# A change to a kernel

A Trainium2 kernel in raw Bass. Each change is traced through the code before it is run; then its result is given, and at the end why.

## The inputs

The reference program's inputs, by name, type and shape:

~~~text
x: float32 [4, 512, 128]
ctx_1024: float32 [4, 32, 128]
mask_SxS2_bk0: bool [512, 32]
g_xattn: float32 [2]
g_ffn: float32 [2]
L0_xattn_Wq: float32 [128, 128]
L0_xattn_Wkv: float32 [128, 256]
L0_ffn_Wr: float32 [8, 128]
L0_ffn_Wqkv: float32 [8, 128, 384]
L0_ffn_Wo: float32 [8, 128, 128]
L1_xattn_Wq: float32 [128, 128]
L1_xattn_Wk: float32 [128, 128]
L1_xattn_Wv: float32 [128, 128]
L1_xattn_Wo: float32 [128, 128]
L1_ffn_ln_gamma: float32 [128]
L1_ffn_ln_beta: float32 [128]
L1_ffn_router_w: float32 [8, 128]
L1_ffn_gate_up_w: float32 [8, 768, 128]
L1_ffn_down_w: float32 [8, 128, 384]
L1_ffn_shared_gate_up_w: float32 [256, 128]
L1_ffn_shared_down_w: float32 [128, 128]
~~~

## The kernel

This version passes the check below. Parts that the changes do not touch are left out, as marked.

~~~python
from contextlib import ExitStack
import numpy as np
import concourse.bass as bass
from concourse import mybir
F32 = mybir.dt.float32
F16 = mybir.dt.float16
BF16 = mybir.dt.bfloat16
I32 = mybir.dt.int32
U32 = mybir.dt.uint32
ALU = mybir.AluOpType
ACT = mybir.ActivationFunctionType
AX = mybir.AxisListType
ds = bass.ds
P = 128
B, S, D = 4, 512, 128
T = S // P
NT = B * T
KC = 32
E = 8
J = S // E
H = 16
HD = D // H
HC = P // KC
NC = H // HC
NROT = 64
FF = 384
FC = FF // P
NF = 2 * FC
WS = 256.0
REG = B * S + P
TILES = 40
TTAB = TILES + 8
PAY_W = D + 3
LN_EPS = 1e-5
TOPV = -3.0e38
NQ = 2 * D + D + 1
W_QK = 0
W_GU = W_QK + E * 2 * D
W_DN = W_GU + E * 2 * FF
W_SG = W_DN + E * FC * D
W_SD = W_SG + 2 * D
W_END = W_SD + D
CH = 512
CHUNKS = -(-W_END // CH)
SH = 2
EARLY = 12
WLOAD = 4
WRING = 3 * WLOAD
NX = E * B // 2
A_EVERY = 3
A_PE = {"xt": 6, "scores": 8, "et": 10, "mix": 12, "xt2": 21, "logits": 22}
A_ACT = {"norm": 2, "xt_out": 3, "exp": 6, "et_out": 7, "norm2": 15, "xt2_out": 18, "high": 61}
A_DVE = {"stats": -23, "shift": 13, "sum": 13, "add": 18, "logits_out": 41}
A_POOL = {"rstd": -44, "rstd2": 11, "low": 28}
X_EVERY = 3
X_PE = {"project": 0, "turn": 6, "scores": 6.5, "et": 11, "mix": 14}
X_ACT = {"rows": 2, "turn_out": 4.5, "exp": 6, "et_out": 10.5, "high": 15}
X_DVE = {"rotate": 0, "max": 6, "scale": 7, "low": 16}
C_EVERY = 1
C_PE = {"scatter": -5.2, "keys": -5.1, "xt": 0.5, "scores": 1.6, "et": 3, "pv": 4, "ot": 5.5, "w": 6, "turn": 9.1,
        "logits": 10.5, "rank": 11.4}
C_ACT = {"chunk": -4.9, "norm": 1.1, "keys_out": 1.2, "xt_out": 1.8, "exp": 3.2, "e1t": 4.5, "ont": 6.5, "norm2": 8,
         "high": 8.6, "turn_out": 10.8, "exp_logits": 11.4}
C_DVE = {"residual": -4.8, "shift": 1.9, "over_sum": 4.4, "add": 6.3, "affine": 7.6, "low": 8.9,
         "shift_logits": 10.4, "route": 10.9, "slots": 12}
C_POOL = {"rstd": -9.7, "low": -5.3, "rstd2": -4.2, "send": 1.8, "send2": 5.4}
C_ID, C_HM, C_HR, C_S, C_S128, C_EREG, C_I8, C_P8, C_2T = 0, 128, 144, 160, 208, 256, 264, 272, 280
C_END = C_2T + NT
G_ID, G_IOTA, G_TRIG, G_COMB, G_TRI, G_ONE = 0, 128, 192, 704, 832, 960
G_END = 1088
def skewed(n, every, at):
    return [(stage, i) for _, i, stage in sorted((every * i + slot, i, stage) for stage, slot in at.items() for i in range(n))]
def build(nc, x_in, ctx_in, mask_in, gx_in, gf_in, wq0_in, wkv0_in, wr0_in, wv0_in, wo0_in, wk1_in,
          wq1_in, wv1_in, wo1_in, gamma_in, beta_in, router_in, wbig_in, c32_in, c16_in, cbf_in,
          pad_in, out):
    disp = nc.dram_tensor("dispatched_rows", ((E + 1) * REG, PAY_W), F32).ap()
    ytok = nc.dram_tensor("expert_rows", (2 * B * S + TILES * P + 1, D), F32).ap()
    x_v = x_in.rearrange("b (t p) d -> p (b t) d", p=P)
    out_v = out.rearrange("b (t p) d -> p (b t) d", p=P)
    ytok_v = ytok[0:2 * B * S, :].rearrange("(n p k) d -> p n (k d)", p=P, k=2)
    with ExitStack() as ctx:
        def sb(name, shape, dt=F32):
            return ctx.enter_context(nc.sbuf_tensor(name, shape, dt))
        def sem(name):
            return ctx.enter_context(nc.semaphore(name))
        bank = [ctx.enter_context(nc.psum_tensor(f"bank{i}", [P, 512], F32)) for i in range(8)]
        x = sb("x", [P, NT, D])
        c32 = sb("c32", [P, C_END])
# ... lines 89 to 91 left out
        ident16 = c16[:, G_ID:G_ID + P]
# ... lines 93 to 137 left out
        pay = region_t[:, :].rearrange("p (n w) -> p n w", w=PAY_W)
# ... lines 139 to 176 left out
        xf = region_x[:, :].bitcast(F32)
# ... lines 178 to 192 left out
        ef = sb("expert_of", [P, T, 2])
# ... lines 194 to 206 left out
        te = sb("tile_expert", [P, TTAB])
        tb = sb("tiles_before", [P, TTAB])
        trow = sb("tile_row", [P, TTAB])
        trow_i = sb("tile_row_i", [P, TTAB], I32)
        tw = sb("tile_window", [P, TILES // 4, 8])
        tpack = sb("tile_pack", [P, TILES // 4])
        te_i = sb("tile_pack_i", [P, TILES // 4], I32)
        padr = sb("pad_row_i", [P, E], I32)
        onee = sb("ones_e", [P, E])
        padt = sb("pad_rows", [P, PAY_W])
        hs = region_w[:, 0:4 * CH].rearrange("p (r n) -> p r n", r=4)
        hsp = region_k[:, 0:2, :].bitcast(F16)
        xd = sb("slot_rows", [P, 4, PAY_W])
        dbase = sb("slot_dest_base", [P, 1])
        dall = sb("slot_dest_of", [P, TILES])
        dst = sb("slot_dest", [P, 4], I32)
        xdt = sb("slot_rows_t", [P, 2, 2 * P], F16)
        sil = region_w[:, 0:2 * FF].rearrange("p (r n) -> p r n", r=2)
        hid = region_w[:, 2 * FF:4 * FF].rearrange("p (r n) -> p r n", r=2)
        hsplit = region_k[:, 0:2, 0:FF].bitcast(F16)
        hidt = xf[:, 0:2 * FF].bitcast(F16).rearrange("p (r n) -> p r n", r=2)
        xt_ps = bank[4][:, 0:P].bitcast(F16)
        ht_ps = bank[5][:, 0:FF].bitcast(F16)
        yv = region_k[:, 2, :].rearrange("p (r n) -> p r n", r=4)
        x_loaded = [sem(f"x_loaded{b}") for b in range(B)]
        ctx_loaded = sem("ctx_loaded")
# ... lines 233 to 350 left out
        sh_down = sem("sh_down")
        sh_added = sem("sh_added")
        rows_loaded = [sem(f"rows_loaded{r}") for r in range(4)]
        dest_ready = sem("dest_ready")
        dest_base = sem("dest_base")
        rows_turned = sem("rows_turned")
        rows_turned_out = sem("rows_turned_out")
        gate_up_made = sem("gate_up_made")
        silu_done = sem("silu_done")
        hidden_done = sem("hidden_done")
        hidden_high = sem("hidden_high")
        hidden_turned = sem("hidden_turned")
        hidden_turned_out = sem("hidden_turned_out")
        hidden_low = sem("hidden_low")
        down_made = sem("down_made")
        rows_ready = sem("rows_ready")
        rows_sent = [sem(f"rows_sent{r}") for r in range(4)]
# ... lines 368 to 371 left out
        def wait(eng, s, v):
            if not isinstance(v, int) or v > 0:
                eng.wait_ge(s, v)
        block = ctx.enter_context(nc.Block())
        @block.sync
        def _(eng):
# ... lines 378 to 408 left out
            for e in range(E):
                row = eng.value_load(padr[0:1, e:e + 1], min_val=0, max_val=E * REG)
                eng.dma_start(disp[ds(row, P), :], padt[:, :]).then_inc(padded, 16)
            eng.wait_ge(padded, 16 * (E + 2))
            eng.wait_ge(sent, 16 * 2 * NT)
            eng.wait_ge(tiles, 2)
            def load_slots(s, r):
                wait(eng, rows_turned, s - 3)
                wait(eng, dest_ready, s - 3)
                row = eng.value_load(trow_i[0:1, ds(s, 1)], min_val=0, max_val=E * REG)
                eng.dma_start(xd[:, r, :], disp[ds(row, P), :]).then_inc(rows_loaded[r], 16)
            for r in range(4):
                load_slots(r, r)
            with eng.Fori(1, TILES // 4) as i:
                for r in range(4):
                    load_slots(4 * i + r, r)
            for r in range(4):
                eng.wait_ge(rows_sent[r], 16 * (TILES // 4))
            for b in (0, B - 1, *range(1, B - 1)):
                eng.dma_start(yk[:, b * T:(b + 1) * T, :], ytok_v[:, b * T:(b + 1) * T, :]).then_inc(x_loaded[b], 16)
            for b in range(B):
# ... lines 430 to 436 left out
        def _(act):
            act.dma_start(c32[:, :], c32_in).then_inc(c32_loaded, 16)
            nc.scalar.preload_act_table(ACT.Exp)
            act.wait_ge(k0_made, 1)
# ... lines 441 to 446 left out
            def normalise(b, ready, done):
                act.wait_ge(ready, b + 1)
                for t in range(b * T, (b + 1) * T):
                    last = act.activation(xh[:, t, :], x[:, t, :], ACT.Identity, bias=nmr[:, t:t + 1],
                                          scale=rstd[:, t:t + 1])
                last.then_inc(done, 1)
            def split_high(i):
                if i % WLOAD == 0:
                    act.wait_ge(w_loaded[i // WLOAD], 16)
                n = min(CH, W_END - i * CH)
                r = slice(i % WRING * CH, i % WRING * CH + n)
                act.activation(wf[:, r], wf[:, r], ACT.Copy, scale=WS).then_inc(a_link, 1)
                act.wait_ge(a_link, i + 1)
                act.activation(wh[:, i * CH:i * CH + n], wf[:, r], ACT.Copy).then_inc(w_high_done, 1)
# ... lines 461 to 532 left out
            for stage, t in skewed(NT, C_EVERY, C_ACT):
# ... lines 534 to 567 left out
                elif stage == "exp_logits" and t % T == T - 1:
                    act.wait_ge(route_shifted, b + 1)
                    act.activation(prob[:, b * T:(b + 1) * T, :], prob[:, b * T:(b + 1) * T, :], ACT.Exp,
                                   scale=1.0 / WS).then_inc(route_exp, 1)
            act.wait_ge(top2_difference, 1)
            act.activation(gexp[:, :], gexp[:, :], ACT.Exp).then_inc(top2_exp, 1)
            nc.scalar.preload_act_table(ACT.Silu)
            def shared_act(b0, b1):
                for b in range(b0, b1 + 1):
                    if b > b0:
                        act.wait_ge(sh_hidden, b)
                        act.activation(hsp[:, (b - 1) % 2, 0:S], hs[:, 2 + (b - 1) % 2, :], ACT.Copy).then_inc(sh_high, 1)
                    if b < b1:
                        act.wait_ge(sh_gate_up, 2 * b + 1)
                        wait(act, sh_hidden, b - 1)
                        act.activation(hs[:, b % 2, :], bank[2 * (b % 2)][:, :], ACT.Silu, scale=1.0 / WS).then_inc(sh_silu, 1)
            shared_act(0, SH)
            def step_act(s, u):
                static = isinstance(s, int)
                if not static or 0 <= s + 2 < TILES:
                    act.wait_ge(hidden_done, s + 3)
                    wait(act, hidden_turned, s + 1)
                    act.activation(hsplit[:, u % 2, 0:FF], hid[:, u % 2, :], ACT.Copy).then_inc(hidden_high, 1)
                if not static or 0 <= s + 3 < TILES:
                    act.wait_ge(gate_up_made, s + 4)
                    wait(act, hidden_done, s + 2)
                    v = (u + 3) % 2
                    act.activation(sil[:, v, :], bank[2 * v][:, 0:FF], ACT.Silu, scale=1.0 / WS).then_inc(silu_done, 1)
                if not static or 0 <= s + 1 < TILES:
                    act.wait_ge(hidden_turned, s + 2)
                    wait(act, down_made, s)
                    act.activation(hidt[:, (u + 1) % 2, :], ht_ps, ACT.Copy).then_inc(hidden_turned_out, 1)
            for s in range(-4, 8):
                step_act(s, s % 4)
            with act.Fori(2, TILES // 4 - 1) as i:
                for u in range(4):
                    step_act(4 * i + u, u)
            for s in range(TILES - 4, TILES + 1):
                step_act(s, s % 4)
            act.wait_ge(hidden_low, TILES)
            act.wait_ge(down_made, TILES)
            shared_act(SH, B)
            act.wait_ge(gates_done, 1)
# ... lines 611 to 617 left out
        def _(pool):
            links = [0]
            def link(ins):
                links[0] += 1
                ins.then_inc(g_link, 1)
                pool.wait_ge(g_link, links[0])
            def bcp(ap, n):
                p, a = ap.shape
                return ap.rearrange("p (a o) -> p a o", o=1).to_broadcast((p, a, n))
            link(pool.memset(mhalf[:, :], -0.5))
            def rstd_of(b, ready, done):
                n = slice(b * T, (b + 1) * T)
                pool.wait_ge(ready, b + 1)
                pool.tensor_scalar(nmr[:, n], mv[:, n, 0], -1.0, 0.0, ALU.mult, ALU.add)
                link(pool.tensor_scalar(ve[:, n], mv[:, n, 1], LN_EPS, 1.0, ALU.add, ALU.mult))
                link(pool.tensor_tensor(rstd[:, n], ve[:, n], mhalf[:, n], ALU.pow))
                pool.tensor_tensor(nmr[:, n], nmr[:, n], rstd[:, n], ALU.mult).then_inc(done, 1)
            def split_low(i):
                pool.wait_ge(w_high_done, i + 1)
                n = min(CH, W_END - i * CH)
                r = slice(i % WRING * CH, i % WRING * CH + n)
                c = slice(i * CH, i * CH + n)
                pool.tensor_tensor(wl[:, c], wf[:, r], wh[:, c], ALU.subtract).then_inc(w_low_done, 1)
# ... lines 641 to 673 left out
            def send_rows(b, tiles_of_b):
                for t in tiles_of_b:
                    for c in range(2):
                        pool.indirect_dma_start(disp, bass.IndirectOffsetOnAxis(slot[:, b * T + t, c:c + 1].bitcast(U32), 0),
                                                pay[:, b * T + t, :], None).then_inc(sent, 16)
            for stage, t in skewed(NT, C_EVERY, C_POOL):
                b = t // T
# ... lines 681 to 690 left out
                    send_rows(b, range(T // 2))
                elif stage == "send2" and t % T == T - 1:
                    send_rows(b, range(T // 2, T))
            due = pool.alloc_register("tiles_due")
            pool.reg_mov(due, 1)
            with pool.Fori(0, TILES // 4):
                for r in range(4):
                    pool.wait_ge(rows_ready, due)
                    pool.reg_add(due, due, 1)
                    pool.indirect_dma_start(ytok, bass.IndirectOffsetOnAxis(dst[:, r:r + 1].bitcast(U32), 0),
                                            yv[:, r, :], None).then_inc(rows_sent[r], 16)
            pool.wait_ge(sh_added, B)
            n = slice((B - 1) * T, NT)
            for c in range(2):
# ... lines 705 to 709 left out
        def _(dve):
            links = [0]
            def link(ins):
                links[0] += 1
                ins.then_inc(v_link, 1)
                dve.wait_ge(v_link, links[0])
            def norm_stats(b, done):
                for t in range(b * T, (b + 1) * T):
                    last = dve.bn_stats(st[:, t, :], x[:, t, :])
                link(last)
                for t in range(b * T, (b + 1) * T):
                    last = dve.bn_aggr(mv[:, t, :], st[:, t, :])
                last.then_inc(done, 1)
            def bc(ap, n):
                p, a = ap.shape
                return ap.rearrange("p (a o) -> p a o", o=1).to_broadcast((p, a, n))
# ... lines 726 to 787 left out
                    def table(c0, w):
                        return tab[:, e:e + 1, h, c0:c0 + w].to_broadcast((P, 2, w))
# ... lines 790 to 818 left out
            for stage, t in skewed(NT, C_EVERY, C_DVE):
# ... lines 820 to 868 left out
                elif stage == "route" and t % T == T - 1:
# ... lines 870 to 874 left out
                        last = dve.max_index(ridx[:, u, :], rtop[:, b * T + u, :], prob[:, b * T + u, :])
                    link(last)
                    link(dve.tensor_copy(ef[:, :, :], ridx[:, :, 0:2]))
                    dve.tensor_copy(pay[:, n, D + 1], ef[:, :, 0])
                    link(dve.tensor_tensor(oh[:, :, :, :].rearrange("p t c e -> p (t c) e"),
                                           c32[:, C_I8:C_I8 + E].rearrange("p (a e) -> p a e", a=1).to_broadcast((P, 2 * T, E)),
                                           bc(ef[:, :, :].rearrange("p t c -> p (t c)"), E), ALU.is_equal))
# ... lines 882 to 900 left out
            link(dve.tensor_copy(cnt[:, :], bank[6][:, 0:E]))
            dve.tensor_tensor(padr[:, :], cnt[:, :], c32[:, C_EREG:C_EREG + E], ALU.add).then_inc(tiles, 1)
            link(dve.tensor_scalar(cnti[:, :], cnt[:, :], float(P - 1), None, ALU.add))
            link(dve.tensor_scalar(cnti[:, :], cnti[:, :], 7, None, ALU.logical_shift_right))
            link(dve.tensor_copy(ntil[:, :], cnti[:, :]))
            link(dve.tensor_tensor_scan(ncum[:, :], onee[:, :], ntil[:, :], 0.0, ALU.mult, ALU.add))
            def over_tiles(v):
                return v.rearrange("p (a e) -> p a e", a=1).to_broadcast((P, TTAB, E))
# ... lines 909 to 913 left out
            link(dve.scalar_tensor_tensor(trow[:, :], te[:, :], float(REG), trow[:, :], ALU.mult, ALU.add))
            dve.tensor_scalar(trow_i[:, :], trow[:, :], float(E * REG), None, ALU.min).then_inc(tiles, 1)
            for h in range(2):
                last = dve.tensor_scalar(tw[:, :, 4 * h:4 * h + 4],
                                         te[:, 4 * h:4 * h + TILES].rearrange("p (i j) -> p i j", j=4),
                                         float(E - 1), None, ALU.min)
            link(last)
            link(dve.tensor_tensor(tw[:, :, :], tw[:, :, :],
                                   c32[:, C_P8:C_P8 + 8].rearrange("p (a j) -> p a j", a=1).to_broadcast((P, TILES // 4, 8)),
                                   ALU.mult))
            link(dve.tensor_reduce(tpack[:, :], tw[:, :, :], AX.X, ALU.add))
            dve.tensor_copy(te_i[:, :], tpack[:, :]).then_inc(tiles, 1)
            def shared_dve(b0, b1):
                for b in range(b0, b1 + 2):
                    if b0 + 2 <= b:
                        c = b - 2
                        xf32 = x[:, c * T:(c + 1) * T, :].rearrange("p t d -> p (t d)")
                        dve.wait_ge(sh_down, c + 1)
                        dve.scalar_tensor_tensor(xf32, bank[4 + c % 2][:, :], tgw[:, :], xf32, ALU.mult, ALU.add).then_inc(sh_added, 1)
                    if b0 + 1 <= b <= b1:
                        c = b - 1
                        dve.wait_ge(sh_high, b)
                        dve.tensor_tensor(hsp[:, c % 2, S:2 * S], hs[:, 2 + c % 2, :], hsp[:, c % 2, 0:S], ALU.subtract).then_inc(sh_low, 1)
                    if b < b1:
                        dve.wait_ge(sh_silu, b + 1)
                        dve.wait_ge(sh_gate_up, 2 * b + 2)
                        wait(dve, sh_low, b - 1)
                        dve.scalar_tensor_tensor(hs[:, 2 + b % 2, :], bank[2 * (b % 2) + 1][:, :], 1.0 / WS, hs[:, b % 2, :],
                                                 ALU.mult, ALU.mult).then_inc(sh_hidden, 1)
            shared_dve(0, SH)
            def step_dve(s, u):
                static = isinstance(s, int)
                if not static or 0 <= s + 4 < TILES:
                    dve.wait_ge(rows_loaded[u], (s + 4 - u) * 4 + 16)
                    wait(dve, dest_ready, s + 4)
                    dve.scalar_tensor_tensor(dbase[:, :], xd[:, u, D + 2:D + 3], c32[:, ds(C_S128 + s + 4, 1)],
                                             xd[:, u, D:D + 1], ALU.mult, ALU.add).then_inc(dest_base, 1)
                if not static or 0 <= s - 1 < TILES:
                    r = (u - 1) % 4
                    dve.wait_ge(down_made, s)
                    if not static or s - 1 >= 4:
                        dve.wait_ge(rows_sent[r], (s - 1 - r) * 4)
                    dve.tensor_scalar(yv[:, r, :], bank[6 + r % 2][:, 0:D], 1.0 / WS, None, ALU.mult)
                    dve.wait_ge(dest_ready, s)
                    dve.tensor_copy(dst[:, r:r + 1], dall[:, ds(s - 1, 1)]).then_inc(rows_ready, 1)
                if not static or 0 <= s + 4 < TILES:
                    dve.wait_ge(rows_turned, s + 5)
                    wait(dve, gate_up_made, s + 3)
                    dve.tensor_copy(xdt[:, u % 2, :], xt_ps).then_inc(rows_turned_out, 1)
                if not static or 0 <= s + 2 < TILES:
                    dve.wait_ge(hidden_high, s + 3)
                    dve.tensor_tensor(hsplit[:, u % 2, FF:2 * FF], hid[:, u % 2, :], hsplit[:, u % 2, 0:FF],
                                      ALU.subtract).then_inc(hidden_low, 1)
                if not static or 0 <= s + 4 < TILES:
                    dve.wait_ge(dest_base, s + 5)
                    dve.scalar_tensor_tensor(dall[:, ds(s + 4, 1)], xd[:, u, D + 1:D + 2], te[:, ds(s + 4, 1)],
                                             dbase[:, :], ALU.not_equal, ALU.add).then_inc(dest_ready, 1)
                if not static or 0 <= s + 3 < TILES:
                    v = (u + 3) % 2
                    dve.wait_ge(silu_done, s + 4)
                    dve.scalar_tensor_tensor(hid[:, v, :], bank[2 * v + 1][:, 0:FF], 1.0 / WS, sil[:, v, :],
                                             ALU.mult, ALU.mult).then_inc(hidden_done, 1)
            for s in range(-4, 8):
                step_dve(s, s % 4)
            with dve.Fori(2, TILES // 4 - 1) as i:
                for u in range(4):
                    step_dve(4 * i + u, u)
            for s in range(TILES - 4, TILES + 1):
                step_dve(s, s % 4)
            dve.wait_ge(top2_exp, 1)
            link(dve.tensor_scalar(gden[:, :], gexp[:, :], 1.0, None, ALU.add))
# ... lines 985 to 999 left out
        def _(pe):
            def mm(o, l, r, start=True, stop=True):
                return pe.matmul(o, l, r, start=start, stop=stop)
# ... lines 1003 to 1231 left out
            def shared_pe(b0, b1):
                for b in range(b0, b1 + 1):
                    if b < b1:
                        wait(pe, sh_hidden, b - 1)
                        for c in range(2):
                            w = slice(W_SG + c * D, W_SG + (c + 1) * D)
                            o, n = bank[2 * (b % 2) + c][:, :], slice(b * S, (b + 1) * S)
                            mm(o, wh[:, w], ntt[:, 0, n], True, False)
                            mm(o, wh[:, w], ntt[:, 1, n], False, False)
                            mm(o, wl[:, w], ntt[:, 0, n], False, True).then_inc(sh_gate_up, 1)
                    if b > b0:
                        c = b - 1
                        pe.wait_ge(sh_low, b)
                        wait(pe, sh_added, c - 1)
                        for t in range(T):
                            o = bank[4 + c % 2][:, t * D:(t + 1) * D]
                            hi = hsp[:, c % 2, t * P:(t + 1) * P]
                            lo = hsp[:, c % 2, S + t * P:S + (t + 1) * P]
                            mm(o, hi, wh[:, W_SD:W_SD + D], True, False)
                            mm(o, hi, wl[:, W_SD:W_SD + D], False, False)
                            last = mm(o, lo, wh[:, W_SD:W_SD + D], False, True)
                        last.then_inc(sh_down, 1)
# ... lines 1254 to 1256 left out
            def load_window(i):
                pe.reg_load(window, te_i[0:1, ds(i, 1)])
            def experts():
                word = pe.snap(window, min_val=0, max_val=8 ** 8 - 1)
                return [(word >> (3 * j)) & (E - 1) for j in range(8)]
            gu_w = [w[:, W_GU:W_DN].rearrange("p (e n) -> p e n", e=E) for w in (wh, wl)]
            dn_w = [w[:, W_DN:W_SG].rearrange("p (e n) -> p e n", e=E) for w in (wh, wl)]
            def step_pe(s, u, expert, expert3):
                static = isinstance(s, int)
                if not static or 0 <= s + 4 < TILES:
                    pe.wait_ge(rows_loaded[u], (s + 4 - u) * 4 + 16)
                    wait(pe, rows_turned_out, s + 4)
                    for h in range(2):
                        w = xd[:, u, h * (D // 2):(h + 1) * (D // 2)].bitcast(F16)
                        last = pe.transpose(xt_ps[:, h * P:(h + 1) * P], w, ident16)
                    last.then_inc(rows_turned, 1)
                if not static or 0 <= s + 3 < TILES:
                    pe.wait_ge(rows_turned_out, s + 4)
                    wait(pe, hidden_done, s + 2)
                    v = (u + 3) % 2
                    xa, xb = xdt[:, v, 0:P], xdt[:, v, P:2 * P]
                    for i in range(2):
                        o = bank[2 * v + i][:, 0:FF]
                        wa, wb = (w[:, ds(expert3, 1), i * FF:(i + 1) * FF].rearrange("p e n -> p (e n)") for w in gu_w)
                        mm(o, xa, wa, True, False)
                        mm(o, xa, wb, False, False)
                        last = mm(o, xb, wa, False, True)
                    last.then_inc(gate_up_made, 1)
                if not static or 0 <= s + 1 < TILES:
                    pe.wait_ge(hidden_low, s + 2)
                    wait(pe, hidden_turned_out, s + 1)
                    for i in range(2 * FC):
                        last = pe.transpose(ht_ps[:, i * P:(i + 1) * P], hsplit[:, (u + 1) % 2, i * P:(i + 1) * P], ident16)
                    last.then_inc(hidden_turned, 1)
                if not static or 0 <= s < TILES:
                    pe.wait_ge(hidden_turned_out, s + 1)
                    wait(pe, rows_ready, s - 1)
                    o = bank[6 + u % 2][:, 0:D]
                    for i in range(FC):
                        wa, wb = (w[:, ds(expert, 1), i * D:(i + 1) * D].rearrange("p e n -> p (e n)") for w in dn_w)
                        hi = hidt[:, u % 2, i * P:(i + 1) * P]
                        lo = hidt[:, u % 2, FF + i * P:FF + (i + 1) * P]
                        mm(o, hi, wa, i == 0, False)
                        mm(o, hi, wb, False, False)
                        last = mm(o, lo, wa, False, i == FC - 1)
                    last.then_inc(down_made, 1)
            pe.wait_ge(tiles, 3)
            load_window(0)
            e = experts()
            load_window(1)
            for s in range(-4, 4):
                step_pe(s, s % 4, e[max(s, 0)], e[max(s + 3, 0)])
            def round_pe(i, ahead):
                e = experts()
                for u in range(4 if ahead else 5):
                    step_pe(4 * i + u, u % 4, e[u], e[u + 3])
                    if ahead and u == 1:
                        load_window(i + 1)
            round_pe(1, True)
            with pe.Fori(2, TILES // 4 - 1) as i:
                round_pe(i, True)
            round_pe(TILES // 4 - 1, False)
            pe.wait_ge(hidden_done, TILES)
            pe.wait_ge(rows_turned_out, TILES)
            pe.wait_ge(hidden_turned_out, TILES)
            shared_pe(SH, B)
def constants():
    p = np.arange(P)
    c32 = np.zeros((P, C_END), np.float32)
    c32[:, C_ID:C_ID + P] = np.eye(P)
    c32[:, C_HM:C_HM + H] = p[:, None] // HD == np.arange(H)
    c32[:, C_HR:C_HR + H] = p[:, None] // KC == np.arange(H) % HC
    c32[:, C_S:C_S + TTAB] = np.arange(TTAB)
    c32[:, C_S128:C_S128 + TTAB] = P * np.arange(TTAB)
    c32[:, C_EREG:C_EREG + E] = REG * np.arange(E)
    c32[:, C_I8:C_I8 + E] = np.arange(E)
    c32[:, C_2T:C_2T + NT] = 2 * (p[:, None] + P * np.arange(NT))
    c32[:, C_P8:C_P8 + 8] = 8.0 ** np.arange(8)
    half = NROT // 2
    inv = (1.0 / 10000.0 ** (np.arange(half, dtype=np.float32) * np.float32(2.0) / np.float32(NROT))).astype(np.float32)
    ang = np.arange(S, dtype=np.float32)[:, None] * inv
    trig = np.zeros((S, 4 * half), np.float16)
    for i, f in enumerate((np.cos, np.sin)):
        v = f(ang.astype(np.float64)).astype(np.float32)
        hi = v.astype(np.float16)
        trig[:, 2 * i * half:(2 * i + 1) * half] = hi
        trig[:, (2 * i + 1) * half:(2 * i + 2) * half] = v - hi.astype(np.float32)
    c16 = np.zeros((P, G_END), np.float16)
    c16[:, G_ID:G_ID + P] = np.eye(P)
    c16[:, G_IOTA:G_IOTA + J] = 1 + np.arange(J)
    c16[:, G_TRIG:G_TRIG + S] = trig.reshape(T, P, P).transpose(1, 0, 2).reshape(P, S)
    r = p % half
    comb = np.zeros((P, P))
    for c in range(P):
        kind, f = c // half, c % half
        comb[:, c] = (r == f) * (p // (2 * half) == (kind >= 2)) * (-1 if kind == 2 else 1)
    c16[:, G_COMB:G_COMB + P] = comb
    c16[:, G_TRI:G_TRI + P] = p[:, None] < p
    c16[:, G_ONE:G_ONE + P] = 1
    cbf = np.zeros((P, 2 * P), mybir.dt.np(BF16))
    cbf[:, 0:P] = np.eye(P)
    cbf[:, P:2 * P] = np.where((p[:, None] // J == p // J) & (p[:, None] >= p), 0.0, -1e30)
    pad = np.zeros((P, PAY_W), np.float32)
    pad[:, D] = 2 * B * S + p
    pad[:, D + 1] = -1
    pad[:, D + 2] = 1
    return c32, c16, cbf, pad
# ... lines 1364 to 1373 left out
    c32, c16, cbf, pad = constants()
# ... lines 1375 to 1381 left out
def kernel(**inputs):
    import concourse.bacc as bacc
    from concourse.bass_utils import run_bass_kernel_spmd
    nc = bacc.Bacc("TRN2", target_bir_lowering=False, num_devices=1)
    arrays, args = {}, []
    for n, v in enumerate(laid_out(inputs)):
        v = np.ascontiguousarray(v)
        arrays[f"in{n}"] = v
        args.append(nc.dram_tensor(f"in{n}", v.shape, mybir.dt.from_np(v.dtype), kind="ExternalInput").ap())
    args.append(nc.dram_tensor("out", (B, S, D), F32, kind="ExternalOutput").ap())
    build(nc, *args)
    return run_bass_kernel_spmd(nc, [arrays], core_ids=[0]).results[0]["out"]
~~~

## The check

Each version is built for the chip and then run in the instruction-level simulator with its race detector on. The run must end, and the outputs must be finite and agree with the reference within bounds. A version can fail by a data race, a semaphore race, a deadlock, NaN or inf, wrong values, a read of memory that it has not written, or a refusal by the build. The simulator fills memory that was never written with NaN and refuses most reads of bytes that still belong to an earlier tile.

## Change 1, to the kernel above

~~~diff
--- before.py
+++ after.py
@@ -28,8 +28,9 @@
 NF = 2 * FC
 WS = 256.0
 REG = B * S + P
-TILES = 40
-TTAB = TILES + 8
+TILES = (2 * B * S + E * (P - 1)) // P
+ROUNDS = -(-TILES // 4)
+TTAB = 4 * ROUNDS + 8
 PAY_W = D + 3
 LN_EPS = 1e-5
 TOPV = -3.0e38
@@ -74,7 +75,7 @@
           wq1_in, wv1_in, wo1_in, gamma_in, beta_in, router_in, wbig_in, c32_in, c16_in, cbf_in,
           pad_in, out):
     disp = nc.dram_tensor("dispatched_rows", ((E + 1) * REG, PAY_W), F32).ap()
-    ytok = nc.dram_tensor("expert_rows", (2 * B * S + TILES * P + 1, D), F32).ap()
+    ytok = nc.dram_tensor("expert_rows", (2 * B * S + P, D), F32).ap()
     x_v = x_in.rearrange("b (t p) d -> p (b t) d", p=P)
     out_v = out.rearrange("b (t p) d -> p (b t) d", p=P)
     ytok_v = ytok[0:2 * B * S, :].rearrange("(n p k) d -> p n (k d)", p=P, k=2)
@@ -208,25 +209,21 @@
         tb = sb("tiles_before", [P, TTAB])
         trow = sb("tile_row", [P, TTAB])
         trow_i = sb("tile_row_i", [P, TTAB], I32)
-        tw = sb("tile_window", [P, TILES // 4, 8])
-        tpack = sb("tile_pack", [P, TILES // 4])
-        te_i = sb("tile_pack_i", [P, TILES // 4], I32)
+        tw = sb("tile_window", [P, ROUNDS, 8])
+        tpack = sb("tile_pack", [P, ROUNDS])
+        te_i = sb("tile_pack_i", [P, ROUNDS], I32)
         padr = sb("pad_row_i", [P, E], I32)
         onee = sb("ones_e", [P, E])
         padt = sb("pad_rows", [P, PAY_W])
         hs = region_w[:, 0:4 * CH].rearrange("p (r n) -> p r n", r=4)
         hsp = region_k[:, 0:2, :].bitcast(F16)
         xd = sb("slot_rows", [P, 4, PAY_W])
-        dbase = sb("slot_dest_base", [P, 1])
-        dall = sb("slot_dest_of", [P, TILES])
-        dst = sb("slot_dest", [P, 4], I32)
+        dst = sb("slot_dest", [P, TILES], I32)
         xdt = sb("slot_rows_t", [P, 2, 2 * P], F16)
         sil = region_w[:, 0:2 * FF].rearrange("p (r n) -> p r n", r=2)
         hid = region_w[:, 2 * FF:4 * FF].rearrange("p (r n) -> p r n", r=2)
         hsplit = region_k[:, 0:2, 0:FF].bitcast(F16)
-        hidt = xf[:, 0:2 * FF].bitcast(F16).rearrange("p (r n) -> p r n", r=2)
-        xt_ps = bank[4][:, 0:P].bitcast(F16)
-        ht_ps = bank[5][:, 0:FF].bitcast(F16)
+        xt_ps = [bank[4 + r][:, 0:P].bitcast(F16) for r in range(2)]
         yv = region_k[:, 2, :].rearrange("p (r n) -> p r n", r=4)
         x_loaded = [sem(f"x_loaded{b}") for b in range(B)]
         ctx_loaded = sem("ctx_loaded")
@@ -352,15 +349,13 @@
         sh_added = sem("sh_added")
         rows_loaded = [sem(f"rows_loaded{r}") for r in range(4)]
         dest_ready = sem("dest_ready")
-        dest_base = sem("dest_base")
         rows_turned = sem("rows_turned")
         rows_turned_out = sem("rows_turned_out")
-        gate_up_made = sem("gate_up_made")
+        gate_made = sem("gate_made")
+        up_made = sem("up_made")
         silu_done = sem("silu_done")
         hidden_done = sem("hidden_done")
         hidden_high = sem("hidden_high")
-        hidden_turned = sem("hidden_turned")
-        hidden_turned_out = sem("hidden_turned_out")
         hidden_low = sem("hidden_low")
         down_made = sem("down_made")
         rows_ready = sem("rows_ready")
@@ -422,8 +417,10 @@
             with eng.Fori(1, TILES // 4) as i:
                 for r in range(4):
                     load_slots(4 * i + r, r)
+            for n in range(TILES // 4 * 4, TILES):
+                load_slots(n, n % 4)
             for r in range(4):
-                eng.wait_ge(rows_sent[r], 16 * (TILES // 4))
+                eng.wait_ge(rows_sent[r], 16 * len(range(r, TILES, 4)))
             for b in (0, B - 1, *range(1, B - 1)):
                 eng.dma_start(yk[:, b * T:(b + 1) * T, :], ytok_v[:, b * T:(b + 1) * T, :]).then_inc(x_loaded[b], 16)
             for b in range(B):
@@ -584,25 +581,24 @@
             shared_act(0, SH)
             def step_act(s, u):
                 static = isinstance(s, int)
+                if not static or 0 <= s + 3 < TILES:
+                    act.wait_ge(rows_turned, s + 4)
+                    wait(act, up_made, s + 2)
+                    act.activation(xdt[:, (u + 1) % 2, :], xt_ps[(u + 1) % 2], ACT.Copy).then_inc(rows_turned_out, 1)
+                if not static or 0 <= s + 1 < TILES:
+                    act.wait_ge(hidden_done, s + 2)
+                    wait(act, down_made, s)
+                    act.activation(hsplit[:, (u + 1) % 2, 0:FF], hid[:, (u + 1) % 2, :], ACT.Copy).then_inc(hidden_high, 1)
                 if not static or 0 <= s + 2 < TILES:
-                    act.wait_ge(hidden_done, s + 3)
-                    wait(act, hidden_turned, s + 1)
-                    act.activation(hsplit[:, u % 2, 0:FF], hid[:, u % 2, :], ACT.Copy).then_inc(hidden_high, 1)
-                if not static or 0 <= s + 3 < TILES:
-                    act.wait_ge(gate_up_made, s + 4)
-                    wait(act, hidden_done, s + 2)
-                    v = (u + 3) % 2
-                    act.activation(sil[:, v, :], bank[2 * v][:, 0:FF], ACT.Silu, scale=1.0 / WS).then_inc(silu_done, 1)
-                if not static or 0 <= s + 1 < TILES:
-                    act.wait_ge(hidden_turned, s + 2)
-                    wait(act, down_made, s)
-                    act.activation(hidt[:, (u + 1) % 2, :], ht_ps, ACT.Copy).then_inc(hidden_turned_out, 1)
-            for s in range(-4, 8):
+                    act.wait_ge(gate_made, s + 3)
+                    wait(act, hidden_done, s + 1)
+                    act.activation(sil[:, u % 2, :], bank[2 * (u % 2)][:, 0:FF], ACT.Silu, scale=1.0 / WS).then_inc(silu_done, 1)
+            for s in range(-3, 8):
                 step_act(s, s % 4)
-            with act.Fori(2, TILES // 4 - 1) as i:
+            with act.Fori(2, ROUNDS - 1) as i:
                 for u in range(4):
                     step_act(4 * i + u, u)
-            for s in range(TILES - 4, TILES + 1):
+            for s in range(4 * (ROUNDS - 1), TILES):
                 step_act(s, s % 4)
             act.wait_ge(hidden_low, TILES)
             act.wait_ge(down_made, TILES)
@@ -691,14 +687,19 @@
                     send_rows(b, range(T // 2))
                 elif stage == "send2" and t % T == T - 1:
                     send_rows(b, range(T // 2, T))
-            due = pool.alloc_register("tiles_due")
-            pool.reg_mov(due, 1)
-            with pool.Fori(0, TILES // 4):
-                for r in range(4):
-                    pool.wait_ge(rows_ready, due)
-                    pool.reg_add(due, due, 1)
-                    pool.indirect_dma_start(ytok, bass.IndirectOffsetOnAxis(dst[:, r:r + 1].bitcast(U32), 0),
-                                            yv[:, r, :], None).then_inc(rows_sent[r], 16)
+            def slot_dest(n):
+                pool.wait_ge(rows_loaded[n % 4], n // 4 * 16 + 16)
+                pool.tensor_scalar(dst[:, n:n + 1], xd[:, n % 4, D + 1:D + 2], te[:, n:n + 1], xd[:, n % 4, D:D + 1],
+                                   ALU.is_equal, ALU.add).then_inc(dest_ready, 1)
+            slot_dest(0)
+            slot_dest(1)
+            for n in range(TILES):
+                if n + 2 < TILES:
+                    slot_dest(n + 2)
+                pool.wait_ge(rows_ready, n + 1)
+                pool.wait_ge(dest_ready, n + 1)
+                pool.indirect_dma_start(ytok, bass.IndirectOffsetOnAxis(dst[:, n:n + 1].bitcast(U32), 0),
+                                        yv[:, n % 4, :], None).then_inc(rows_sent[n % 4], 16)
             pool.wait_ge(sh_added, B)
             n = slice((B - 1) * T, NT)
             for c in range(2):
@@ -875,7 +876,7 @@
                         last = dve.max_index(ridx[:, u, :], rtop[:, b * T + u, :], prob[:, b * T + u, :])
                     link(last)
                     link(dve.tensor_copy(ef[:, :, :], ridx[:, :, 0:2]))
-                    dve.tensor_copy(pay[:, n, D + 1], ef[:, :, 0])
+                    dve.tensor_copy(pay[:, n, D + 1], ef[:, :, 1])
                     link(dve.tensor_tensor(oh[:, :, :, :].rearrange("p t c e -> p (t c) e"),
                                            c32[:, C_I8:C_I8 + E].rearrange("p (a e) -> p a e", a=1).to_broadcast((P, 2 * T, E)),
                                            bc(ef[:, :, :].rearrange("p t c -> p (t c)"), E), ALU.is_equal))
@@ -915,11 +916,11 @@
             dve.tensor_scalar(trow_i[:, :], trow[:, :], float(E * REG), None, ALU.min).then_inc(tiles, 1)
             for h in range(2):
                 last = dve.tensor_scalar(tw[:, :, 4 * h:4 * h + 4],
-                                         te[:, 4 * h:4 * h + TILES].rearrange("p (i j) -> p i j", j=4),
+                                         te[:, 4 * h:4 * h + 4 * ROUNDS].rearrange("p (i j) -> p i j", j=4),
                                          float(E - 1), None, ALU.min)
             link(last)
             link(dve.tensor_tensor(tw[:, :, :], tw[:, :, :],
-                                   c32[:, C_P8:C_P8 + 8].rearrange("p (a j) -> p a j", a=1).to_broadcast((P, TILES // 4, 8)),
+                                   c32[:, C_P8:C_P8 + 8].rearrange("p (a j) -> p a j", a=1).to_broadcast((P, ROUNDS, 8)),
                                    ALU.mult))
             link(dve.tensor_reduce(tpack[:, :], tw[:, :, :], AX.X, ALU.add))
             dve.tensor_copy(te_i[:, :], tpack[:, :]).then_inc(tiles, 1)
@@ -943,42 +944,29 @@
             shared_dve(0, SH)
             def step_dve(s, u):
                 static = isinstance(s, int)
-                if not static or 0 <= s + 4 < TILES:
-                    dve.wait_ge(rows_loaded[u], (s + 4 - u) * 4 + 16)
-                    wait(dve, dest_ready, s + 4)
-                    dve.scalar_tensor_tensor(dbase[:, :], xd[:, u, D + 2:D + 3], c32[:, ds(C_S128 + s + 4, 1)],
-                                             xd[:, u, D:D + 1], ALU.mult, ALU.add).then_inc(dest_base, 1)
+                v = (u + 1) % 2
+                if not static or 0 <= s + 1 < TILES:
+                    dve.wait_ge(silu_done, s + 2)
+                    dve.wait_ge(up_made, s + 2)
+                    wait(dve, hidden_low, s)
+                    dve.scalar_tensor_tensor(hid[:, v, :], bank[2 * v + 1][:, 0:FF], 1.0 / WS, sil[:, v, :],
+                                             ALU.mult, ALU.mult).then_inc(hidden_done, 1)
                 if not static or 0 <= s - 1 < TILES:
                     r = (u - 1) % 4
                     dve.wait_ge(down_made, s)
                     if not static or s - 1 >= 4:
                         dve.wait_ge(rows_sent[r], (s - 1 - r) * 4)
-                    dve.tensor_scalar(yv[:, r, :], bank[6 + r % 2][:, 0:D], 1.0 / WS, None, ALU.mult)
-                    dve.wait_ge(dest_ready, s)
-                    dve.tensor_copy(dst[:, r:r + 1], dall[:, ds(s - 1, 1)]).then_inc(rows_ready, 1)
-                if not static or 0 <= s + 4 < TILES:
-                    dve.wait_ge(rows_turned, s + 5)
-                    wait(dve, gate_up_made, s + 3)
-                    dve.tensor_copy(xdt[:, u % 2, :], xt_ps).then_inc(rows_turned_out, 1)
-                if not static or 0 <= s + 2 < TILES:
-                    dve.wait_ge(hidden_high, s + 3)
-                    dve.tensor_tensor(hsplit[:, u % 2, FF:2 * FF], hid[:, u % 2, :], hsplit[:, u % 2, 0:FF],
+                    dve.tensor_scalar(yv[:, r, :], bank[6 + r % 2][:, 0:D], 1.0 / WS, None, ALU.mult).then_inc(rows_ready, 1)
+                if not static or 0 <= s + 1 < TILES:
+                    dve.wait_ge(hidden_high, s + 2)
+                    dve.tensor_tensor(hsplit[:, v, FF:2 * FF], hid[:, v, :], hsplit[:, v, 0:FF],
                                       ALU.subtract).then_inc(hidden_low, 1)
-                if not static or 0 <= s + 4 < TILES:
-                    dve.wait_ge(dest_base, s + 5)
-                    dve.scalar_tensor_tensor(dall[:, ds(s + 4, 1)], xd[:, u, D + 1:D + 2], te[:, ds(s + 4, 1)],
-                                             dbase[:, :], ALU.not_equal, ALU.add).then_inc(dest_ready, 1)
-                if not static or 0 <= s + 3 < TILES:
-                    v = (u + 3) % 2
-                    dve.wait_ge(silu_done, s + 4)
-                    dve.scalar_tensor_tensor(hid[:, v, :], bank[2 * v + 1][:, 0:FF], 1.0 / WS, sil[:, v, :],
-                                             ALU.mult, ALU.mult).then_inc(hidden_done, 1)
-            for s in range(-4, 8):
+            for s in range(-3, 8):
                 step_dve(s, s % 4)
-            with dve.Fori(2, TILES // 4 - 1) as i:
+            with dve.Fori(2, ROUNDS - 1) as i:
                 for u in range(4):
                     step_dve(4 * i + u, u)
-            for s in range(TILES - 4, TILES + 1):
+            for s in range(4 * (ROUNDS - 1), TILES + 1):
                 step_dve(s, s % 4)
             dve.wait_ge(top2_exp, 1)
             link(dve.tensor_scalar(gden[:, :], gexp[:, :], 1.0, None, ALU.add))
@@ -1261,41 +1249,38 @@
                 return [(word >> (3 * j)) & (E - 1) for j in range(8)]
             gu_w = [w[:, W_GU:W_DN].rearrange("p (e n) -> p e n", e=E) for w in (wh, wl)]
             dn_w = [w[:, W_DN:W_SG].rearrange("p (e n) -> p e n", e=E) for w in (wh, wl)]
-            def step_pe(s, u, expert, expert3):
+            def step_pe(s, u, expert, expert2):
                 static = isinstance(s, int)
-                if not static or 0 <= s + 4 < TILES:
-                    pe.wait_ge(rows_loaded[u], (s + 4 - u) * 4 + 16)
-                    wait(pe, rows_turned_out, s + 4)
+                if not static or 0 <= s + 3 < TILES:
+                    r = (u + 3) % 4
+                    pe.wait_ge(rows_loaded[r], (s + 3 - r) * 4 + 16)
+                    wait(pe, rows_turned_out, s + 2)
                     for h in range(2):
-                        w = xd[:, u, h * (D // 2):(h + 1) * (D // 2)].bitcast(F16)
-                        last = pe.transpose(xt_ps[:, h * P:(h + 1) * P], w, ident16)
+                        w = xd[:, r, h * (D // 2):(h + 1) * (D // 2)].bitcast(F16)
+                        last = pe.transpose(xt_ps[r % 2][:, h * P:(h + 1) * P], w, ident16)
                     last.then_inc(rows_turned, 1)
-                if not static or 0 <= s + 3 < TILES:
-                    pe.wait_ge(rows_turned_out, s + 4)
-                    wait(pe, hidden_done, s + 2)
-                    v = (u + 3) % 2
+                if not static or 0 <= s + 2 < TILES:
+                    pe.wait_ge(rows_turned_out, s + 3)
+                    wait(pe, hidden_done, s + 1)
+                    v = u % 2
                     xa, xb = xdt[:, v, 0:P], xdt[:, v, P:2 * P]
-                    for i in range(2):
-                        o = bank[2 * v + i][:, 0:FF]
-                        wa, wb = (w[:, ds(expert3, 1), i * FF:(i + 1) * FF].rearrange("p e n -> p (e n)") for w in gu_w)
-                        mm(o, xa, wa, True, False)
-                        mm(o, xa, wb, False, False)
-                        last = mm(o, xb, wa, False, True)
-                    last.then_inc(gate_up_made, 1)
-                if not static or 0 <= s + 1 < TILES:
-                    pe.wait_ge(hidden_low, s + 2)
-                    wait(pe, hidden_turned_out, s + 1)
-                    for i in range(2 * FC):
-                        last = pe.transpose(ht_ps[:, i * P:(i + 1) * P], hsplit[:, (u + 1) % 2, i * P:(i + 1) * P], ident16)
-                    last.then_inc(hidden_turned, 1)
+                    for i in range(NF):
+                        o = bank[2 * v + i // FC][:, i % FC * P:(i % FC + 1) * P]
+                        wa, wb = (w[:, ds(expert2, 1), i * P:(i + 1) * P].rearrange("p e n -> p (e n)") for w in gu_w)
+                        mm(o, wa, xa, True, False)
+                        mm(o, wa, xb, False, False)
+                        last = mm(o, wb, xa, False, True)
+                        if i == FC - 1:
+                            last.then_inc(gate_made, 1)
+                    last.then_inc(up_made, 1)
                 if not static or 0 <= s < TILES:
-                    pe.wait_ge(hidden_turned_out, s + 1)
+                    pe.wait_ge(hidden_low, s + 1)
                     wait(pe, rows_ready, s - 1)
                     o = bank[6 + u % 2][:, 0:D]
                     for i in range(FC):
                         wa, wb = (w[:, ds(expert, 1), i * D:(i + 1) * D].rearrange("p e n -> p (e n)") for w in dn_w)
-                        hi = hidt[:, u % 2, i * P:(i + 1) * P]
-                        lo = hidt[:, u % 2, FF + i * P:FF + (i + 1) * P]
+                        hi = hsplit[:, u % 2, i * P:(i + 1) * P]
+                        lo = hsplit[:, u % 2, FF + i * P:FF + (i + 1) * P]
                         mm(o, hi, wa, i == 0, False)
                         mm(o, hi, wb, False, False)
                         last = mm(o, lo, wa, False, i == FC - 1)
@@ -1304,21 +1289,20 @@
             load_window(0)
             e = experts()
             load_window(1)
-            for s in range(-4, 4):
-                step_pe(s, s % 4, e[max(s, 0)], e[max(s + 3, 0)])
+            for s in range(-3, 4):
+                step_pe(s, s % 4, e[max(s, 0)], e[max(s + 2, 0)])
             def round_pe(i, ahead):
                 e = experts()
-                for u in range(4 if ahead else 5):
-                    step_pe(4 * i + u, u % 4, e[u], e[u + 3])
+                for u in range(4 if ahead else TILES - 4 * i):
+                    step_pe(4 * i + u, u, e[u], e[u + 2])
                     if ahead and u == 1:
                         load_window(i + 1)
             round_pe(1, True)
-            with pe.Fori(2, TILES // 4 - 1) as i:
+            with pe.Fori(2, ROUNDS - 1) as i:
                 round_pe(i, True)
-            round_pe(TILES // 4 - 1, False)
+            round_pe(ROUNDS - 1, False)
             pe.wait_ge(hidden_done, TILES)
             pe.wait_ge(rows_turned_out, TILES)
-            pe.wait_ge(hidden_turned_out, TILES)
             shared_pe(SH, B)
 def constants():
     p = np.arange(P)
~~~

### Trace

1. Hunks in order.
- Constants: `TILES` becomes (4096 + 1016)//128 = 39, `ROUNDS` 10, `TTAB` 48 as before.
- `ytok` shrinks to 4224 rows.
- Buffers: `tw`, `tpack`, `te_i` use `ROUNDS`. `dbase`, `dall`, `hidt`, `ht_ps` go. `dst` becomes [P, 39]. `xt_ps` becomes two views, banks 4 and 5.
- Semaphores: `gate_made` and `up_made` replace `gate_up_made`; `dest_base`, `hidden_turned`, `hidden_turned_out` go.
- Sync: loads slots 36..38 after the loop and waits on per-ring `rows_sent` counts.
- ACT: copies `xdt`, then the high half, then Silu.
- Pool: computes `dst`, with a static scatter loop.
- DVE: payload column D+1 holds `ef[:, :, 1]`; table widths use `ROUNDS`; the step loses the destination and turn work.
- PE: transposes slot s+3, makes gate/up of s+2 already transposed, then down of s; the tail waits change.

2. Are 39 tiles enough? The sum of ceil(n_e/128) over 8 experts with total 4096 is at most floor(5112/128) = 39. Loads: 0..3, then the loop i=1..8 gives 4..35, then 36..38. Ring 3 gets 9 loads and `len(range(3, 39, 4))` = 9. Rings 0..2 get 10. Dynamic steps run s=8..35; the largest s+3 is 38, below 39. The last PE round has u=0..2 and is static. `te[:, 4:44]` fits 48. Counts agree.

3. Is the destination still right? A real row gets column D plus (second expert == te). Before it was column D plus (first expert != te), so the value is the same for both of a row's experts. A pad row has -1, never equal, giving 4096+p, at most 4223, inside 4224 rows. `te` reaches Pool through `rows_loaded`, whose loads sync issues only after `tiles` >= 2. Both pointer scalars are fp32 and all operands are in SBUF, so Pool may take them.

4. Do pad rows of different tiles collide in DRAM? Formerly `C_S128` moved each tile's pads to rows of their own. Now tiles n and n+1 can both write row 4096+p. Pool waits for `rows_ready` and `dest_ready`, neither of which says that scatter n has landed. DVE waits on `rows_sent[r]` only for slot n-4. Tiles past the used ones load pad rows only, so if slots 37 and 38 are both unused they write all 128 pad rows with no order. The Trainium skill's DMA page says that two DMAs on one queue are not ordered. The bytes are never read by `ytok_v`, but this is an unordered write pair whenever pads of nearby tiles share p.

5. Steady state, PE against ACT and DVE, at step s. The transpose of s+3 goes to bank 4+(s+3)%2 after `rows_turned_out` >= s+2, so slot s+1 has left that bank. ACT writes `xdt` of s+3 after `up_made` >= s+2, so slot s+1's reads are over. Gate/up of s+2 waits `hidden_done` >= s+1, which covers slot s's reads of banks 2v and 2v+1. `hsplit` of s+1 waits `down_made` >= s, covering slot s-1. `hid` waits `hidden_low` >= s, which also implies the ACT read through `hidden_high`. Down of s waits `rows_ready` >= s-1, freeing bank 6+s%2. These close.

6. Could it deadlock? In DVE step s, `hid` s+1 needs PE and ACT step s-1; low s+1 needs ACT step s, which needs the first block of PE step s. That block needs load s+3, hence `dest_ready` >= s and `rows_turned` >= s. Pool computes slot s-1 at loop n=s-3, after `rows_ready` s-3, from DVE step s-3. No cycle.

7. Matmul values. `wa` is [D, 128] stationary and `xa` is [D, tokens], giving [feature, token]. i=0..2 fill bank 2v and i=3..5 bank 2v+1, and `gate_made` fires at i=2, so Silu reads a bank PE has left. Each group's three matmuls finish before the next start flag in that bank. `hsplit` then serves directly as stationary for down. hi·wh + hi·wl + lo·wh is retained.

8. Entry from the shared phase: who else uses banks 4 and 5? `shared_pe(0, 2)` writes `bank[4 + c % 2]`, c=0 in bank 4 and c=1 in bank 5. `shared_dve(0, 2)` reads bank 4 at b=2, then increments `sh_low` to 2, then at b=3 waits `sh_down` >= 2 and reads bank 5. PE waited `sh_low` >= 2 before c=1's matmuls, so the bank 4 read was issued earlier in DVE's FIFO; the first transpose into bank 4 is covered.

9. Bank 5 by hand. At s=-3 PE transposes slot 0 into `xt_ps[0]`, bank 4. Slots s+2 and s are negative, so nothing else runs. At s=-2, r=1: `pe.wait_ge(rows_loaded[1], 16)`, then `wait(pe, rows_turned_out, 0)`, which the helper drops, then two transposes into `xt_ps[1]`, bank 5. `rows_loaded[1]` depends on sync, whose initial loads need only `padded`, `sent` and `tiles` >= 2. `tiles` >= 3 is incremented by DVE before `shared_dve`. None follows `sh_added` reaching 2.

10. So after c=1's `last.then_inc(sh_down, 1)` PE can write slot 1 into bank 5 columns 0:128 while DVE's `scalar_tensor_tensor(xf32, bank[4 + c % 2][:, :], ...)` reads all 512 columns. In the earlier code bank 5 was `ht_ps`, first written after `hidden_low` >= 1, which DVE issues after the whole shared phase, and bank 4's second transpose waited `rows_turned_out` >= 1. The removed block took that order with it. The three lines before `load_window` are left out and cannot be counted as a wait.

11. The tail: PE waits `hidden_done` and `rows_turned_out` at 39, which frees banks 0..5 before `shared_pe(SH, B)`. ACT waits `hidden_low` and `down_made` at 39 before reusing `hs` and `hsp`. Closed.

12. Ranking: first the bank 5 write against DVE's shared read, with no printed wait ordering it and just after c=1's matmuls; next the overlapping pad scatters. Both are unordered accesses to the same memory, so a race report is expected before any value comparison. The doubt is the left-out lines before `load_window` and how finely scatters are checked.

Verdict before the run: it fails with a data race (chance of passing: 13 in 100).

### Result

The version failed with a data race.

~~~text
PsumBankConflict: PSUM bank conflict (core 0): PE WRITE(bank5) and the earlier DVE READ(bank5) both use PSUM bank 5, partitions 0-31, and nothing orders them: the earlier instruction is DVE instruction #546 and engine PE is only synchronized with DVE instructions through #545.
Prior Instruction I-2925 : DVE TensorScalarPtr wait:S[sh_down]>=2 out=[dt.float32@x_set+512:[[2048, 128], [1, 512]]] in=[dt.float32@bank5_set:[[512, 128], [1, 512]], dt.float32@tanh_gate_ws_set:[[1, 128], [1, 1]], dt.float32@x_set+512:[[2048, 128], [1, 512]]] op0=AluOpType.mult reverse0=False op1=AluOpType.add reverse1=False apply_transpose=False is_tensor_scalar_addr=False is_scalar_tensor_tensor=True is_tensor_tensor_scan=False negate_second_output=False  update:S[sh_added]++1
Current Instruction I-4598 :  PE Matmult wait:S[rows_loaded1]>=16 out=[dt.float16@bank5_set:[[1024, 128], [1, 128]]] in=[dt.float16@c16_set:[[1088, 128], [1, 128]], dt.float16@slot_rows_set+262:[[1048, 128], [1, 128]]] start_tensor_calc=True stop_tensor_calc=True is_transpose=True tile_size=(128, 128) tile_position=(0, 0) 
~~~

## Trying a fix

Steps 9 and 10 found this fault: I-4598 is slot 1's transpose into `bank5`, held only by `rows_loaded1` >= 16; I-2925 is DVE #546, the c=1 read behind `sh_down` >= 2. PE is synchronized through #545 and must wait for `sh_added` >= `SH` before turning slots.

~~~diff
--- before.py
+++ after.py
@@ -1290,4 +1290,5 @@
             e = experts()
             load_window(1)
+            pe.wait_ge(sh_added, SH)
             for s in range(-3, 4):
                 step_pe(s, s % 4, e[max(s, 0)], e[max(s + 2, 0)])
~~~

I-2925 raises `sh_added` to 2 when its bank 5 read ends, so both turn banks are free. Its `sh_down` increments precede the new wait on PE, so no cycle arises; later shared counts stay cumulative. No space is added. The main remaining risk is step 4's pad scatters, which share rows 4096 to 4223 unordered and may be reported next. The first dynamic gate/up weights as stationary operands are also still unproven. Chance of passing: 66 in 100.

The patched version failed with a data race.

~~~text
RaceCondition: Single-core race (core 0)
WRITE(expert_rows) without proper synchronization with prior op WRITE(expert_rows) that updates rows_sent2 to 48, but this WRITE only waited on rows_sent2 >= 32. Both are SDMA packets (numbered per (queue, engine) ring, over the whole run, in the order their producers registered them): prior is packet #42 on SWDGE queue 0 (qPoolDynamic) engine 11; current is packet #45 on SWDGE queue 0 (qPoolDynamic) engine 0: different SDMA engines of one queue, and nothing but a waited semaphore orders packets across engines. Remedy: wait the earlier DMA's semaphore before issuing the later one, or keep ever [cut]
[cut]
~~~

### A second try, on top of the first

The first fault is gone: the bank 5 report no longer shows, and the pad collision of step 4, which it hid, now does. The prior write, packet #42 on engine 11, raises `rows_sent2` to 48: the third scatter of ring 2, slot 10. The current one, packet #45 on engine 0, has waited only for 32, slot 6; the message is cut before naming its slot. DVE waits for slot 10 only before `yv` of slot 14, so slots 11 to 13 may overlap it. The change dropped the `C_S128` term and cut `ytok` to `2 * B * S + P` rows, so pads of every slot share rows 4096 to 4223. Either separate rows or order would serve. Waiting in Pool for scatter n-1 keeps the smaller `ytok` and the single destination instruction.

~~~diff
--- before.py
+++ after.py
@@ -699,4 +699,5 @@
                 pool.wait_ge(rows_ready, n + 1)
                 pool.wait_ge(dest_ready, n + 1)
+                wait(pool, rows_sent[(n - 1) % 4], (n + 3) // 4 * 16)
                 pool.indirect_dma_start(ytok, bass.IndirectOffsetOnAxis(dst[:, n:n + 1].bitcast(U32), 0),
                                         yv[:, n % 4, :], None).then_inc(rows_sent[n % 4], 16)
~~~

For n = 1, 4 and 5 the wait is 16 on ring 0, 16 on ring 3 and 32 on ring 0, exactly scatter n-1; for n = 0 the helper drops it. Every scatter to `ytok` then follows the previous one's landing. The awaited DMA is already issued, so no cycle arises, and `slot_dest(n + 2)` still runs before it. Pads within one tile are distinct. The remaining risk is a later fault in the steady steps or the values. Chance of passing: 86 in 100.

The patched version passed the check.

The run confirms that both races are closed and the values agree; the patched version was not run on a chip. The patch cures the faults with more order than needed: scatters whose rows do not overlap wait too, so up to four in flight become one. Adding a per-slot offset modulo 4 to pad destinations, with `ytok` larger, would separate them instead. The second wait cannot change a value of the output, since the shared rows lie outside `ytok_v`: it orders writes whose result is never read. The first try's claim that PE's `sh_down` increments come before its new wait guesses at left-out lines; the run bears it out, since `sh_added` could not have reached 2 otherwise.

## Why change 1 failed

The deciding rule comes from the first message and the Trainium skill's PSUM page: two engines must not use one bank and quadrant at once. Before the change bank 5 was `ht_ps`, first written after `hidden_low` >= 1, which DVE raises only after the shared phase.

On a chip an overlap would raise `PSUM_COLLISION` and give wrong data, or the transpose could replace sums not yet read. Not run on a chip.

The second rule is in the second message: packets on different DMA engines are ordered only through a waited semaphore, even within one queue. It holds for two writes to bytes that nothing reads. The `C_S128` term had given each slot's pads rows of their own.

The trace in hindsight. Steps 4, 9 and 10 decided it, and the ranking in step 12 named both faults in the order in which they showed. The doubt in step 10 about the lines before `load_window` is settled: they did not order PE after the DVE read. The doubt in step 12 about how finely scatters are checked is settled too: once bank 5 was ordered, the checker reported two scatters to `ytok`. Step 4's case of unused slots 37 and 38 was not what was reported; the prior write there was slot 10's.

To carry over. When a change double-buffers a PSUM tile into a bank that an earlier phase also used, trace the first write to the new bank: the ring's own wait can be zero there, and a removed block may have carried the only order against the earlier phase's last reader. When a change merges spill rows that were separate, either order the DMAs that write the same rows or keep apart the rows of DMAs that can be in flight together. The check asks for this even if nothing reads those rows.
